# Attention phase: reload of the residual accumulator moved to the batch end, and the waits around the evacuation of the attention output bank trimmed

A Trainium2 kernel in raw Bass, reviewed for correctness before it was run.

## The reference

~~~python
import numpy as np
import jax
import jax.numpy as jnp
def _softmax(x, axis=-1):
    return jax.nn.softmax(x, axis=axis)
def _gelu(x):
    return jax.nn.gelu(x, approximate=True)
def _silu(x):
    return jax.nn.silu(x)
def _sigmoid(x):
    return jax.nn.sigmoid(x)
def _layernorm(x, axis=-1, eps=1e-05):
    m = jnp.mean(x, axis=axis, keepdims=True)
    v = jnp.var(x, axis=axis, keepdims=True)
    return (x - m) / jnp.sqrt(v + eps)
def _scatter_add(tgt, idx, src, axis=0):
    return tgt.at[idx].add(src)
def _segment_sum(src, seg, n):
    return jax.ops.segment_sum(src, seg, n)
kernel_name = 'mk_xattn_ffn_d1_seqx_r4_dea7b6'
def setup_inputs(seed: int=0):
    np.random.seed(seed)
    _w = jnp.asarray
    def _rec_inputs():
        import jax
        import jax.numpy as jnp
        _rk = jax.random.key(seed)
        x = 0.002226 + 0.9996 * jax.random.normal(jax.random.fold_in(_rk, 1), (4, 512, 256), jnp.float32)
        _lenS = 512 - jax.random.randint(jax.random.fold_in(_rk, 7), (4,), 0, max(1, 512 // 4) + 1, jnp.int32)
        _lenS2 = 1024 - jax.random.randint(jax.random.fold_in(_rk, 8), (4,), 0, max(1, 1024 // 4) + 1, jnp.int32)
        _ctx_1024P = jax.random.normal(jax.random.fold_in(_rk, 11), (4, 16, 256), jnp.float32)
        _ctx_1024c = jax.random.dirichlet(jax.random.fold_in(_rk, 511), 0.3 * jnp.ones((16,), jnp.float32), (4, 1024))
        _ctx_1024t = jnp.einsum('bsk,bkd->bsd', _ctx_1024c, _ctx_1024P)
        _ctx_1024t = _ctx_1024t * jax.lax.rsqrt(jnp.mean(jnp.square(_ctx_1024t)) + 1e-12) * 0.953939
        ctx_1024 = -7.10856e-05 + 0.999911 * (_ctx_1024t + 0.3 * jax.random.normal(jax.random.fold_in(_rk, 611), (4, 1024, 256), jnp.float32))
        return (x, ctx_1024)
    x, ctx_1024 = _rec_inputs()
    def _L0_xattn_setup():
        import jax, jax.numpy as jnp
        import numpy as np
        DIM = 256
        HEAD_DIM = 64
        NUM_HEADS = 8
        INNER = HEAD_DIM * NUM_HEADS
        ROT_DIM = HEAD_DIM
        ROPE_BASE = 10000.0
        EPS = 1e-05
        def layer_norm(x, g, b):
            mu = jnp.mean(x, axis=-1, keepdims=True)
            var = jnp.var(x, axis=-1, keepdims=True)
            return (x - mu) * jax.lax.rsqrt(var + EPS) * g + b
        def rope_rotate_k(k):
            n = k.shape[1]
            half = ROT_DIM // 2
            inv_freq = 1.0 / ROPE_BASE ** (jnp.arange(0, ROT_DIM, 2, dtype=jnp.float32) / ROT_DIM)
            theta = jnp.arange(n, dtype=jnp.float32)[:, None] * inv_freq[None, :]
            angles = jnp.concatenate([theta, theta], axis=-1)
            cos = jnp.cos(angles)[None, :, None, :].astype(k.dtype)
            sin = jnp.sin(angles)[None, :, None, :].astype(k.dtype)
            k_rope, k_pass = (k[..., :ROT_DIM], k[..., ROT_DIM:])
            neg_half = jnp.concatenate([-k_rope[..., half:], k_rope[..., :half]], axis=-1)
            k_rope = k_rope * cos + neg_half * sin
            return jnp.concatenate([k_rope, k_pass], axis=-1)
        key = jax.random.key(seed)
        ks = jax.random.split(key, 5)
        b, n, m = (8, 2048, 64)
        s = 1.0 / np.sqrt(DIM)
        return {'x': jax.random.normal(ks[0], (b, n, DIM), jnp.float32), 'latents': jax.random.normal(ks[1], (b, m, DIM), jnp.float32), 'gamma_x': jnp.ones((DIM,), jnp.float32), 'beta_x': jnp.zeros((DIM,), jnp.float32), 'gamma_l': jnp.ones((DIM,), jnp.float32), 'beta_l': jnp.zeros((DIM,), jnp.float32), 'Wq': jax.random.normal(ks[2], (DIM, INNER), jnp.float32) * s, 'Wkv': jax.random.normal(ks[3], (DIM, 2 * INNER), jnp.float32) * s, 'Wo': jax.random.normal(ks[4], (INNER, DIM), jnp.float32) * (1.0 / np.sqrt(INNER))}
    _L0_xattn_all = _L0_xattn_setup()
    _L0_xattn_in = {k: v for k, v in _L0_xattn_all.items() if k in ('gamma_x', 'beta_x', 'gamma_l', 'beta_l', 'Wq', 'Wkv', 'Wo')}
    del _L0_xattn_all
    def _L0_ffn_setup():
        import jax, jax.numpy as jnp
        import numpy as np
        BLOCK = 32
        W_BITS = 4
        ACT_BITS = 16
        def act_qdq(x):
            qmax = 2.0 ** (ACT_BITS - 1) - 1.0
            scale = jnp.maximum(jnp.max(jnp.abs(x)) / qmax, 1e-12)
            return jnp.clip(jnp.round(x / scale), -qmax - 1.0, qmax) * scale
        def fixed_qdq_u16(x):
            scale = 1.0 / 65536.0
            return jnp.clip(jnp.round(x / scale), 0.0, 65535.0) * scale
        def lpbq_dequant(w):
            O, I = w.shape
            qmax = 2.0 ** (W_BITS - 1) - 1.0
            wb = w.reshape(O, I // BLOCK, BLOCK)
            s = jnp.maximum(jnp.max(jnp.abs(wb), axis=-1, keepdims=True) / qmax, 1e-12)
            wq = jnp.clip(jnp.round(wb / s), -qmax - 1.0, qmax) * s
            return wq.reshape(O, I)
        key = jax.random.key(seed)
        k1, k2, k3, k4 = jax.random.split(key, 4)
        B, S, H, I = (2, 1024, 256, 768)
        x = jax.random.normal(k1, (B, S, H), jnp.float32)
        w_gate = jax.random.normal(k2, (I, H), jnp.float32) * 0.02
        w_up = jax.random.normal(k3, (I, H), jnp.float32) * 0.02
        w_down = jax.random.normal(k4, (H, I), jnp.float32) * 0.02
        return {'x': x, 'w_gate': w_gate, 'w_up': w_up, 'w_down': w_down}
    _L0_ffn_all = _L0_ffn_setup()
    _L0_ffn_in = {k: v for k, v in _L0_ffn_all.items() if k in ('w_gate', 'w_up', 'w_down')}
    del _L0_ffn_all
    return {'x': x, 'ctx_1024': ctx_1024, 'L0_xattn_gamma_x': _L0_xattn_in['gamma_x'], 'L0_xattn_beta_x': _L0_xattn_in['beta_x'], 'L0_xattn_gamma_l': _L0_xattn_in['gamma_l'], 'L0_xattn_beta_l': _L0_xattn_in['beta_l'], 'L0_xattn_Wq': _L0_xattn_in['Wq'], 'L0_xattn_Wkv': _L0_xattn_in['Wkv'], 'L0_xattn_Wo': _L0_xattn_in['Wo'], 'L0_ffn_w_gate': _L0_ffn_in['w_gate'], 'L0_ffn_w_up': _L0_ffn_in['w_up'], 'L0_ffn_w_down': _L0_ffn_in['w_down']}
def reference(x, ctx_1024, L0_xattn_gamma_x, L0_xattn_beta_x, L0_xattn_gamma_l, L0_xattn_beta_l, L0_xattn_Wq, L0_xattn_Wkv, L0_xattn_Wo, L0_ffn_w_gate, L0_ffn_w_up, L0_ffn_w_down):
    import jax
    import jax.numpy as jnp
    def _L0_xattn_ref(x, latents, gamma_x, beta_x, gamma_l, beta_l, Wq, Wkv, Wo):
        import jax, jax.numpy as jnp
        import numpy as np
        DIM = 256
        HEAD_DIM = 64
        NUM_HEADS = 8
        INNER = HEAD_DIM * NUM_HEADS
        ROT_DIM = HEAD_DIM
        ROPE_BASE = 10000.0
        EPS = 1e-05
        def layer_norm(x, g, b):
            mu = jnp.mean(x, axis=-1, keepdims=True)
            var = jnp.var(x, axis=-1, keepdims=True)
            return (x - mu) * jax.lax.rsqrt(var + EPS) * g + b
        def rope_rotate_k(k):
            n = k.shape[1]
            half = ROT_DIM // 2
            inv_freq = 1.0 / ROPE_BASE ** (jnp.arange(0, ROT_DIM, 2, dtype=jnp.float32) / ROT_DIM)
            theta = jnp.arange(n, dtype=jnp.float32)[:, None] * inv_freq[None, :]
            angles = jnp.concatenate([theta, theta], axis=-1)
            cos = jnp.cos(angles)[None, :, None, :].astype(k.dtype)
            sin = jnp.sin(angles)[None, :, None, :].astype(k.dtype)
            k_rope, k_pass = (k[..., :ROT_DIM], k[..., ROT_DIM:])
            neg_half = jnp.concatenate([-k_rope[..., half:], k_rope[..., :half]], axis=-1)
            k_rope = k_rope * cos + neg_half * sin
            return jnp.concatenate([k_rope, k_pass], axis=-1)
        b, n, _ = x.shape
        m = latents.shape[1]
        h, d = (NUM_HEADS, HEAD_DIM)
        scale = d ** (-0.5)
        xn = layer_norm(x, gamma_x, beta_x)
        ln = layer_norm(latents, gamma_l, beta_l)
        q = (ln @ Wq).reshape(b, m, h, d)
        kv_x = xn @ Wkv
        k_x, v_x = (kv_x[..., :INNER], kv_x[..., INNER:])
        kv_l = ln @ Wkv
        k_l, v_l = (kv_l[..., :INNER], kv_l[..., INNER:])
        k_x = k_x.reshape(b, n, h, d)
        v_x = v_x.reshape(b, n, h, d)
        k_x = rope_rotate_k(k_x)
        q = jnp.transpose(q, (0, 2, 1, 3)) * scale
        k_x = jnp.transpose(k_x, (0, 2, 1, 3))
        v_x = jnp.transpose(v_x, (0, 2, 1, 3))
        k_l = jnp.transpose(k_l.reshape(b, m, h, d), (0, 2, 1, 3))
        v_l = jnp.transpose(v_l.reshape(b, m, h, d), (0, 2, 1, 3))
        k = jnp.concatenate([k_x, k_l], axis=2)
        v = jnp.concatenate([v_x, v_l], axis=2)
        sim = jnp.einsum('bhid,bhjd->bhij', q, k)
        attn = jax.nn.softmax(sim, axis=-1)
        out = jnp.einsum('bhij,bhjd->bhid', attn, v)
        out = jnp.transpose(out, (0, 2, 1, 3)).reshape(b, m, INNER)
        return out @ Wo
    def _L0_ffn_ref(x, w_gate, w_up, w_down):
        import jax, jax.numpy as jnp
        import numpy as np
        BLOCK = 32
        W_BITS = 4
        ACT_BITS = 16
        def act_qdq(x):
            qmax = 2.0 ** (ACT_BITS - 1) - 1.0
            scale = jnp.maximum(jnp.max(jnp.abs(x)) / qmax, 1e-12)
            return jnp.clip(jnp.round(x / scale), -qmax - 1.0, qmax) * scale
        def fixed_qdq_u16(x):
            scale = 1.0 / 65536.0
            return jnp.clip(jnp.round(x / scale), 0.0, 65535.0) * scale
        def lpbq_dequant(w):
            O, I = w.shape
            qmax = 2.0 ** (W_BITS - 1) - 1.0
            wb = w.reshape(O, I // BLOCK, BLOCK)
            s = jnp.maximum(jnp.max(jnp.abs(wb), axis=-1, keepdims=True) / qmax, 1e-12)
            wq = jnp.clip(jnp.round(wb / s), -qmax - 1.0, qmax) * s
            return wq.reshape(O, I)
        x = act_qdq(x)
        up = act_qdq(x @ lpbq_dequant(w_up).T)
        gate = act_qdq(x @ lpbq_dequant(w_gate).T)
        sig = fixed_qdq_u16(jax.nn.sigmoid(gate))
        gate = act_qdq(gate * sig)
        o = act_qdq(gate * up)
        return o @ lpbq_dequant(w_down).T
    x = x + _L0_xattn_ref(ctx_1024, _layernorm(x, axis=-1), L0_xattn_gamma_x, L0_xattn_beta_x, L0_xattn_gamma_l, L0_xattn_beta_l, L0_xattn_Wq, L0_xattn_Wkv, L0_xattn_Wo)
    x = x + _L0_ffn_ref(_layernorm(x, axis=-1), L0_ffn_w_gate, L0_ffn_w_up, L0_ffn_w_down)
    return x
_drawn_inputs = setup_inputs
def setup_inputs(seed=0):
    import zlib
    import numpy as np
    out = dict(_drawn_inputs(seed))
    spreads = {'L0_xattn_gamma_x': (1.0, 0.2),
     'L0_xattn_beta_x': (0.0, 0.1),
     'L0_xattn_gamma_l': (1.0, 0.6),
     'L0_xattn_beta_l': (0.0, 0.1)}
    factors = {}
    for name, (base, spread) in spreads.items():
        noise = np.random.default_rng([zlib.crc32(name.encode()), seed]).standard_normal(out[name].shape)
        drawn = base * np.exp(spread * noise) if base else spread * noise
        out[name] = jnp.asarray(drawn.astype(out[name].dtype))
    for name, factor in factors.items():
        out[name] = (out[name] * factor).astype(out[name].dtype)
    return out
~~~

## The kernel before

This version passed the check below.

Parts that the change does not touch are left out, as marked.

~~~python
from contextlib import ExitStack
import concourse.bass as bass
from concourse import mybir
F32 = mybir.dt.float32
F32R = mybir.dt.float32r
ALU = mybir.AluOpType
ACT = mybir.ActivationFunctionType
AX = mybir.AxisListType
B, NQ, NC, D = 4, 512, 1024, 256
H, HD = 8, 64
INNER = H * HD
NK = NC + NQ
QT = NQ // 128
KT = NK // 128
PAIRS = H // 2
DK = D // 128
FF = 768
BLK = 32
EPS = 1e-5
SCALE = float(HD) ** -0.5
KC = KT // QT
def slot_jobs(l, last):
    p, fin = l // 2 + 1, (l - 3) // 2
    new = not (last and p >= PAIRS)
    s = [[[], [], []] for _ in range(QT)]
    if l % 2 == 0:
        if new and l == 6:
# ... lines 28 to 35 left out
    else:
# ... lines 37 to 40 left out
        if fin >= 0:
            s[1][2].append(("RB", fin, 0))
            s[2][1].append(("WO", fin, 0))
            s[2][2].append(("WO", fin, 1))
        if l == 5 and not last:
            s[3] = [[("LN", 0, 0)], [("LN", 0, 1)], []]
    return s
FIRST_JOBS = [("LN", g, k) for g in range(3) for k in range(DK)] + [
# ... lines 49 to 52 left out
JOBS_BEFORE = len(FIRST_JOBS) + count_jobs(range(0, 2), False)
JOBS_BATCH = count_jobs(range(2, 10), False)
assert JOBS_BEFORE % 2 == 0 and JOBS_BATCH % 2 == 0
def build_attention(nc, x, ctx_in, g_x, b_x, g_l, b_l, Wq, Wkv, Wo, cos, sin, eye, x1):
    with ExitStack() as st:
        def sb(name, shape, dt=F32):
            return st.enter_context(nc.sbuf_tensor(name, shape, dt))
        def ps(name, shape):
            return st.enter_context(nc.psum_tensor(name, shape, F32))
        def sem(name):
            return st.enter_context(nc.semaphore(name))
# ... lines 64 to 68 left out
        keys = [sb(f"keys{i}", [128, 2, NK], F32R) for i in range(2)]
        vals = [sb(f"vals{i}", [128, KT, 2, 2, HD], F32R) for i in range(2)]
        qs = [sb(f"qs{i}", [128, 2, 2, NQ], F32R) for i in range(2)]
        prob = [sb(f"prob{i}", [128, QT, NK]) for i in range(2)]
        pth = sb("pth", [128, 2, NQ], F32R)
        ptl = sb("ptl", [128, 2, NQ], F32R)
        parts = [sb(f"parts{i}", [128, 2, NQ], F32R) for i in range(2)]
        rot = sb("rot", [128, NQ])
        kcos = sb("kcos", [128, NQ])
        vt = sb("vt", [128, NQ])
        oc = sb("oc", [128, NQ])
        osum = sb("osum", [128, NQ])
        oh = sb("oh", [128, NQ], F32R)
        ol = sb("ol", [128, NQ], F32R)
        woh = sb("woh", [128, PAIRS, D], F32R)
        wol = sb("wol", [128, PAIRS, D], F32R)
        xacc = sb("xacc", [128, QT, D])
        tok = [sb(f"tok{i}", [128, QT, D]) for i in range(2)]
        fb = sb("fb", [128, NQ])
        cos_s = sb("cos_s", [128, NC])
        sin_s = sb("sin_s", [128, NC])
        ident = sb("ident", [128, 128])
        gb = sb("gb", [128, 2, 2, DK])
        stat = sb("stat", [128, QT, 6])
        mv = sb("mv", [128, 2, QT, 2])
        lnt = sb("lnt", [128, 6, QT])
        negh = sb("negh", [128, QT])
        nmax = sb("nmax", [128, 8])
        carry = sb("carry", [128, 2])
        sums = sb("sums", [128, 2, QT, 2])
        rinv = sb("rinv", [128, QT * 2])
        S = ps("S", [128, NK])
        PT = [ps(f"PT{i}", [128, NQ]) for i in range(2)]
        O = ps("O", [128, NQ])
        J = [ps(f"J{i}", [128, NQ]) for i in range(2)]
        const_in = sem("const_in")
        wo_in = sem("wo_in")
        negh_set = sem("negh_set")
        wqk_in, wv_in = sem("wqk_in"), sem("wv_in")
        wqk_hi, wv_hi = sem("wqk_hi"), sem("wv_hi")
        wqk_done, wv_done = sem("wqk_done"), sem("wv_done")
        wo_hi, wo_done = sem("wo_hi"), sem("wo_done")
        tok_in = [sem(f"tok_in{i}") for i in range(2)]
        stat_done, mv_done = sem("stat_done"), sem("mv_done")
        ln_step, tok_done = sem("ln_step"), sem("tok_done")
        xn_hi, xn_full, xn_done = sem("xn_hi"), sem("xn_full"), sem("xn_done")
        job_ready = sem("job_ready")
        job_done = [sem(f"job_done{i}") for i in range(2)]
        part_hi = sem("part_hi")
        rot_done, k_step = sem("rot_done"), sem("k_step")
        dealt = [sem(f"dealt{i}") for i in range(2)]
        v_hi = sem("v_hi")
        s_ready, max_done, exp_done = sem("s_ready"), sem("max_done"), sem("exp_done")
        t_ready, ph_done, pl_done, pv_done = sem("t_ready"), sem("ph_done"), sem("pl_done"), sem("pv_done")
        oc_done, os_done = sem("oc_done"), sem("os_done")
        rinv_done, rb_done = sem("rinv_done"), sem("rb_done")
        oh_done, ol_done = sem("oh_done"), sem("ol_done")
        xacc_in, x1_out = sem("xacc_in"), sem("x1_out")
        def wait(eng, s, value):
            if isinstance(value, int) and value <= 0:
                return
            eng.wait_ge(s, value)
        class Jobs:
            def __init__(self):
                self.at = 0
                self.turns_b = 0
            def take(self, b):
                c = self.at
                self.at += 1
                self.bank = (c % 2)
                self.n = c + JOBS_BATCH * b if not isinstance(b, int) else c
                self.turn = c // 2 + (JOBS_BATCH // 2) * b if not isinstance(b, int) else c // 2
                return self
        def program(eng, slot, first, batch_start=None, batch_end=None):
            jobs = Jobs()
            first(jobs)
            for l in range(0, 2):
                for qt in range(QT):
                    slot(0, l, qt, False, slot_jobs(l, False)[qt], jobs)
            assert jobs.at == JOBS_BEFORE
            with eng.Fori(0, B - 1) as b:
                if batch_start:
                    batch_start(b)
                for l in range(2, 10):
                    for qt in range(QT):
                        slot(b, l, qt, False, slot_jobs(l, False)[qt], jobs)
                if batch_end:
                    batch_end(b, jobs)
            jobs.at = JOBS_BEFORE + JOBS_BATCH * (B - 1)
            b = B - 1
            if batch_start:
                batch_start(b)
            for l in range(2, 10):
                for qt in range(QT):
                    slot(b, l, qt, True, slot_jobs(l, True)[qt], jobs)
            if batch_end:
                batch_end(b, jobs)
        def lin(b, per, const):
            return b * per + const
        def has_scores(l, last):
            return not (last and l >= H)
        def has_tiles(l, last):
            return l >= 1 and not (last and l > H)
        block = st.enter_context(nc.Block())
        @block.sync
        def _(sp):
            def load_tok(batch, grp):
                slot = grp % 2
                src = x[bass.ds(batch * QT, QT)] if grp == 0 else \
                    ctx_in[bass.ds(batch * (NC // 128) + (grp - 1) * QT, QT)]
                sp.dma_start(tok[slot][:, :, :], src.rearrange("t p d -> p t d")).then_inc(tok_in[slot], 16)
            def load_wqk(pn, p):
                wait(sp, wqk_done, pn)
                c = p % PAIRS * 128
                sp.dma_start(wraw[:, :, 0, :], Wq.rearrange("(k p) n -> p k n", p=128)[:, :, c:c + 128]).then_inc(wqk_in, 16)
                sp.dma_start(wraw[:, :, 1, :], Wkv.rearrange("(k p) n -> p k n", p=128)[:, :, c:c + 128]).then_inc(wqk_in, 16)
            def load_wv(pn, p):
                wait(sp, wv_done, pn)
                c = INNER + p % PAIRS * 128
                sp.dma_start(wraw[:, :, 2, :], Wkv.rearrange("(k p) n -> p k n", p=128)[:, :, c:c + 128]).then_inc(wv_in, 16)
            load_tok(0, 0)
            load_tok(0, 1)
            sp.dma_start(ident[:, :], eye).then_inc(const_in, 16)
            for i, (g, bt) in enumerate(((g_x, b_x), (g_l, b_l))):
                sp.dma_start(gb[:, i, 0, :], g.rearrange("(k p) -> p k", p=128), allow_slow_non_contiguous=True).then_inc(const_in, 16)
                sp.dma_start(gb[:, i, 1, :], bt.rearrange("(k p) -> p k", p=128), allow_slow_non_contiguous=True).then_inc(const_in, 16)
            load_wqk(0, 0)
            load_wv(0, 0)
            sp.dma_start(cos_s[:, :], cos).then_inc(const_in, 16)
            sp.dma_start(sin_s[:, :], sin).then_inc(const_in, 16)
            sp.dma_start(prob[0][:, 0, 0:PAIRS * D].rearrange("p (k n) -> p k n", k=PAIRS),
                         Wo.rearrange("(k p) n -> p k n", p=128)).then_inc(wo_in, 16)
            def job(b, l, last, k, j):
                kind, p, i = k
                if kind in "QK":
                    m = {("Q", 0): 0, ("K", 0): 1, ("K", 2): 2, ("K", 1): 3}[(kind, i)]
                    s = m % 2
                    if kind == "K" and i < 2:
                        wait(sp, k_step, lin(b, 4 * 2 * PAIRS, 4 * (2 * p + i + 1)))
                    else:
                        wait(sp, job_done[j.bank], j.turn + 1)
                    for h in range(2):
                        for t in range(2):
                            if kind == "Q":
                                sp.dma_start(qs[p % 2][64 * t:64 * t + 64, h, :, :].bitcast(F32),
                                             parts[s][64 * h:64 * h + 64, :, :].bitcast(F32)).then_inc(dealt[s], 16)
                            else:
                                sp.dma_start(keys[p % 2][64 * t:64 * t + 64, h, i * NQ:(i + 1) * NQ].bitcast(F32),
                                             parts[s][64 * h:64 * h + 64, t, :].bitcast(F32)).then_inc(dealt[s], 16)
                if kind == "LN" and p == 0 and i == DK - 1:
                    wait(sp, job_ready, j.n + 1)
                    nb = b + 1 if l is not None else 0
                    load_tok(nb, 2)
            def slot(b, l, qt, last, js, jobs):
                if qt == 0 and l % 2 == 1 and not (last and l // 2 + 2 >= PAIRS):
                    load_wqk(lin(b, PAIRS, l // 2 + 2), l // 2 + 2)
                if qt == 0 and l % 2 == 0 and not (last and l // 2 + 1 >= PAIRS):
                    load_wv(lin(b, PAIRS, l // 2 + 1), l // 2 + 1)
                for ks in js:
                    for k in ks:
                        job(b, l, last, k, jobs.take(b))
            def first(jobs):
                for k in FIRST_JOBS:
                    job(0, None, False, k, jobs.take(0))
                load_wqk(1, 1)
            def batch_start(b):
                wait(sp, x1_out, b * 16)
                sp.dma_start(xacc[:, :, :], x[bass.ds(b * QT, QT)].rearrange("t p d -> p t d")).then_inc(xacc_in, 16)
                if not isinstance(b, int):
                    wait(sp, s_ready, lin(b, 4 * H, 4 * 2 + 1))
                    load_tok(b + 1, 0)
                    load_tok(b + 1, 1)
            def batch_end(b, jobs):
                c = jobs.at - 1
                wait(sp, job_done[c % 2], (c // 2 + 1 + (JOBS_BATCH // 2) * b) if not isinstance(b, int) else c // 2 + 1)
                wait(sp, job_done[(c - 1) % 2], ((c - 1) // 2 + 1 + (JOBS_BATCH // 2) * b) if not isinstance(b, int) else (c - 1) // 2 + 1)
                sp.dma_start(x1[bass.ds(b * QT, QT)].rearrange("t p d -> p t d"), xacc[:, :, :]).then_inc(x1_out, 16)
            program(sp, slot, first, batch_start, batch_end)
            sp.wait_ge(x1_out, 16 * B)
        @block.tensor
        def _(pe):
            def three(out, lh, ll, rh, rl, n=DK):
                steps = [(a, c, k) for k in range(n) for a, c in ((lh, rh), (ll, rh), (lh, rl))]
                for i, (a, c, k) in enumerate(steps):
                    mm = pe.matmul(out, a(k), c(k), start=i == 0, stop=i == len(steps) - 1)
                return mm
            def job(b, l, k, j):
                kind, p, i = k
                wait(pe, job_done[j.bank], j.turn)
                out = J[j.bank]
                if kind == "LN":
                    nb = b + 1 if l is not None else 0
                    wait(pe, tok_done, nb * 3 + p + 1)
                    for t in range(QT):
                        mm = pe.transpose(out[:, t * 128:(t + 1) * 128], tok[p % 2][:, t, i * 128:(i + 1) * 128], ident[:, :])
                elif kind in "QKV":
                    pn = lin(b, PAIRS, p)
                    w = {"Q": 0, "K": 1, "V": 2}[kind]
                    wait(pe, wv_done if kind == "V" else wqk_done, pn + 1)
                    nb = b + p // PAIRS
                    grp = {"Q": 1, "K": (2, 3, 1)[i], "V": 3}[kind]
                    wait(pe, xn_done, nb * (3 * DK) + DK * grp)
                    c = NC if kind == "Q" else i * NQ
                    mm = three(out[:, :], lambda k: wh[:, k, w, :], lambda k: wl[:, k, w, :],
                               lambda k: xnh[:, k, c:c + NQ], lambda k: xnl[:, k, c:c + NQ])
                elif kind == "VT":
                    wait(pe, job_done[v_bank[0]], v_turn[0])
                    for t in range(4):
                        mm = pe.transpose(out[:, t * 128:(t + 1) * 128], vt[:, t * 128:(t + 1) * 128], ident[:, :])
                elif kind == "RB":
                    wait(pe, rb_done, lin(b, PAIRS, p + 1))
                    for t in range(QT):
                        mm = pe.transpose(out[:, t * 128:(t + 1) * 128], oc[:, t * 128:(t + 1) * 128], ident[:, :])
                elif kind == "WO":
                    wait(pe, ol_done, lin(b, PAIRS, p + 1))
                    for t in range(2):
                        qt = 2 * i + t
                        mm = three(out[:, t * D:(t + 1) * D], lambda k: oh[:, qt * 128:(qt + 1) * 128],
                                   lambda k: ol[:, qt * 128:(qt + 1) * 128],
                                   lambda k: woh[:, p % PAIRS, :], lambda k: wol[:, p % PAIRS, :], 1)
                if kind == "V":
                    v_bank[0], v_turn[0] = j.bank, j.turn + 1
                mm.then_inc(job_ready, 1)
            v_bank, v_turn = [0], [0]
            def values(g, c, kt, h, par):
                wait(pe, pl_done, c + 1)
                if kt == 0:
                    wait(pe, os_done, g)
                v = vals[par][:, kt, h, :, :].rearrange("p a d -> p (a d)")
                pe.matmul(O[:, :], v, pth[:, kt % 2, :], start=kt == 0, stop=False)
                pe.matmul(O[:, :], v, ptl[:, kt % 2, :], start=False, stop=kt == KT - 1).then_inc(pv_done, 1)
            def slot(b, l, qt, last, js, jobs):
                if has_scores(l, last):
                    par, h = l // 2 % 2, l % 2
                    t = lin(b, 4 * H, 4 * l + qt)
                    if qt == 0 and h == 0:
                        for s in range(2):
                            wait(pe, dealt[s], lin(b, 64 * 2 * PAIRS, 64 * 2 * (l // 2 + 1)))
                    wait(pe, exp_done, t)
                    for c in range(NK // 512):
                        for part in range(2):
                            mm = pe.matmul(S[:, c * 512:(c + 1) * 512], qs[par][:, h, part, qt * 128:(qt + 1) * 128],
                                           keys[par][:, h, c * 512:(c + 1) * 512], start=part == 0, stop=part == 1)
                    mm.then_inc(s_ready, 1)
                pl = l - 1
                for k in range(KC):
                    kt = KC * qt + k
                    if has_tiles(l, last):
                        c = lin(b, KT * H, KT * pl + kt)
                        if qt == 0 and k == 0:
                            wait(pe, exp_done, lin(b, 4 * H, 4 * l))
                        wait(pe, pl_done, c - 1)
                        for q in range(QT):
                            mm = pe.transpose(PT[kt % 2][:, q * 128:(q + 1) * 128],
                                              prob[pl % 2][:, q, kt * 128:(kt + 1) * 128], ident[:, :])
                        mm.then_inc(t_ready, 1)
                    if kt > 0:
                        vl, vkt = pl, kt - 1
                    else:
                        vl, vkt = pl - 1, KT - 1
                    if vl >= 0 and not (last and vl >= H):
                        g = lin(b, H, vl)
                        values(g, lin(b, KT * H, KT * vl + vkt), vkt, vl % 2, vl // 2 % 2)
                    for kk in js[k]:
                        job(b, l, kk, jobs.take(b))
            def first(jobs):
                wait(pe, const_in, 16 * 7)
                for k in FIRST_JOBS:
                    job(0, None, k, jobs.take(0))
            program(pe, slot, first)
        @block.scalar
        def _(act):
            def split_wqk(pn):
                wait(act, wqk_in, 32 * (pn + 1))
                nc.scalar.activation(wh[:, :, 0:2, :], wraw[:, :, 0:2, :], ACT.Copy).then_inc(wqk_hi, 1)
            def split_wv(pn):
                wait(act, wv_in, 16 * (pn + 1))
                nc.scalar.activation(wh[:, :, 2, :], wraw[:, :, 2, :], ACT.Copy).then_inc(wv_hi, 1)
            def job(b, l, k, j):
                kind, p, i = k
                src = J[j.bank]
                if kind == "LN":
                    nb = b + 1 if l is not None else 0
                    wait(act, job_ready, j.n + 1)
                    g = 1 if p == 0 else 0
                    col = NC if p == 0 else (p - 1) * NQ
                    nc.scalar.activation(xnh[:, i, col:col + NQ], src[:, :], ACT.Identity, scale=gb[:, g, 0, i:i + 1],
                                         bias=gb[:, g, 1, i:i + 1]).then_inc(xn_hi, 1)
                elif kind == "Q" or (kind == "K" and i == 2):
                    wait(act, job_ready, j.n + 1)
                    m = 0 if kind == "Q" else 2
                    wait(act, dealt[0], lin(b, 64 * 2 * PAIRS, 64 * (2 * p + m // 2)))
                    nc.scalar.activation(parts[0][:, 0, :], src[:, :], ACT.Copy,
                                         scale=SCALE if kind == "Q" else 1.0).then_inc(part_hi, 1)
                elif kind == "K":
                    wait(act, job_ready, j.n + 1)
                    wait(act, k_step, lin(b, 4 * 2 * PAIRS, 4 * (2 * p + i)))
                    for q in range(4):
                        o = q ^ 1
                        mm = nc.scalar.activation(rot[32 * q:32 * q + 32, :], src[32 * o:32 * o + 32, :], ACT.Copy)
                    mm.then_inc(rot_done, 1)
                elif kind == "V":
                    wait(act, job_ready, j.n + 1)
                    nc.scalar.activation(vt[:, :], src[:, :], ACT.Copy).then_inc(job_done[j.bank], 1)
                elif kind == "VT":
                    wait(act, job_ready, j.n + 1)
                    nc.scalar.activation(vals[p % 2][:, 4 * i:4 * i + 4, :, 0, :],
                                         src[:, :].rearrange("p (k h d) -> p k h d", k=4, h=2), ACT.Copy).then_inc(v_hi, 1)
                elif kind == "RB":
                    wait(act, job_done[j.bank], j.turn + 1)
                    nc.scalar.activation(oh[:, :], osum[:, :], ACT.Copy).then_inc(oh_done, 1)
            def leading(b, c, kt):
                wait(act, t_ready, c + 1)
                wait(act, pv_done, c - 1)
                nc.scalar.activation(pth[:, kt % 2, :], PT[kt % 2][:, :], ACT.Copy).then_inc(ph_done, 1)
            def slot(b, l, qt, last, js, jobs):
                for k in range(KC):
                    kt = KC * qt + k
                    if has_tiles(l, last):
                        leading(b, lin(b, KT * H, KT * (l - 1) + kt), kt)
                    if qt == 0 and k == 0 and l >= 2:
                        g = lin(b, H, l - 2)
                        h = l % 2
                        wait(act, pv_done, lin(b, KT * H, KT * (l - 1)))
                        wait(act, os_done, g)
                        nc.scalar.activation(oc[64 * h:64 * h + 64, :], O[64 - 64 * h:128 - 64 * h, :], ACT.Copy).then_inc(oc_done, 1)
                    for kk in js[k]:
                        job(b, l, kk, jobs.take(b))
                    if k == 1 and has_scores(l, last):
                        t = lin(b, 4 * H, 4 * l + qt)
                        wait(act, max_done, t + 1)
                        nc.scalar.activation(prob[l % 2][:, qt, :], S[:, :], ACT.Exp, bias=nmax[:, (4 * l + qt) % 8:(4 * l + qt) % 8 + 1],
                                             accum_out=sums[:, l // 2 % 2, qt, l % 2:l % 2 + 1]).then_inc(exp_done, 1)
                if qt == 1 and l % 2 == 1 and not (last and l // 2 + 2 >= PAIRS):
                    split_wqk(lin(b, PAIRS, l // 2 + 2))
                if qt == 1 and l % 2 == 0 and not (last and l // 2 + 1 >= PAIRS):
                    split_wv(lin(b, PAIRS, l // 2 + 1))
            def first(jobs):
                wait(act, const_in, 16 * 7)
                split_wqk(0)
                split_wv(0)
                wait(act, wo_in, 16)
                nc.scalar.activation(woh[:, :, :], prob[0][:, 0, 0:PAIRS * D].rearrange("p (k n) -> p k n", k=PAIRS),
                                     ACT.Copy).then_inc(wo_hi, 1)
                for k in FIRST_JOBS:
                    job(0, None, k, jobs.take(0))
                wait(act, wo_done, 1)
                wait(act, job_ready, len(FIRST_JOBS))
                split_wqk(1)
            program(act, slot, first)
        @block.vector
        def _(dve):
            def stats(batch, grp):
                s = grp % 2
                n = batch * 3 + grp
                turns = batch * (2 if s == 0 else 1) + (grp // 2)
                wait(dve, tok_in[s], (turns + 1) * 16)
                wait(dve, mv_done, n)
                for t in range(QT):
                    mm = dve.bn_stats(stat[:, t, :], tok[s][:, t, :])
                mm.then_inc(stat_done, 1)
                wait(dve, stat_done, n + 1)
                dve.memset(carry[:, 0:1], 0.0)
                for t in range(QT):
                    mm = dve.bn_aggr(mv[:, s, t, :], stat[:, t, :])
                mm.then_inc(mv_done, 1)
            def job(b, l, k, j):
                kind, p, i = k
                src = J[j.bank]
                done = job_done[j.bank]
                if kind == "LN":
                    nb = b + 1 if l is not None else 0
                    n = nb * (3 * DK) + DK * p + i
                    g = 1 if p == 0 else 0
                    wait(dve, xn_hi, n + 1)
                    wait(dve, xn_done, n)
                    dve.tensor_scalar(fb[:, :], src[:, :], gb[:, g, 0, i:i + 1], gb[:, g, 1, i:i + 1],
                                      ALU.mult, ALU.add).then_inc(done, 1)
                elif kind == "Q":
                    wait(dve, part_hi, lin(b, 2 * PAIRS, 2 * p + 1))
                    dve.scalar_tensor_tensor(parts[0][:, 1, :], src[:, :], SCALE, parts[0][:, 0, :].bitcast(F32),
                                             ALU.mult, ALU.subtract).then_inc(done, 1)
                elif kind == "K" and i == 2:
                    wait(dve, part_hi, lin(b, 2 * PAIRS, 2 * p + 2))
                    dve.tensor_tensor(parts[0][:, 1, :], src[:, :], parts[0][:, 0, :].bitcast(F32),
                                      ALU.subtract).then_inc(done, 1)
                elif kind == "K":
                    wait(dve, rot_done, lin(b, 2 * PAIRS, 2 * p + i + 1))
                    dve.tensor_tensor(kcos[:, :], src[:, :], cos_s[:, i * NQ:(i + 1) * NQ], ALU.mult).then_inc(done, 1)
                elif kind == "VT":
                    wait(dve, v_hi, lin(b, 3 * PAIRS, 3 * p + i + 1))
                    v = vals[p % 2]
                    dve.tensor_tensor(v[:, 4 * i:4 * i + 4, :, 1, :], src[:, :].rearrange("p (k h d) -> p k h d", k=4, h=2),
                                      v[:, 4 * i:4 * i + 4, :, 0, :].bitcast(F32), ALU.subtract).then_inc(done, 1)
                elif kind == "RB":
                    wait(dve, job_ready, j.n + 1)
                    dve.tensor_tensor(osum[:, :], src[:, :], osum[:, :], ALU.mult).then_inc(done, 1)
                elif kind == "WO":
                    wait(dve, job_ready, j.n + 1)
                    if p == 0:
                        wait(dve, xacc_in, lin(b, 16, 16))
                    dve.tensor_tensor(xacc[:, 2 * i:2 * i + 2, :], src[:, :].rearrange("p (t d) -> p t d", t=2),
                                      xacc[:, 2 * i:2 * i + 2, :], ALU.add).then_inc(done, 1)
            def slot(b, l, qt, last, js, jobs):
                if has_scores(l, last):
                    t = lin(b, 4 * H, 4 * l + qt)
                    c = (4 * l + qt) % 8
                    wait(dve, s_ready, t + 1)
                    dve.tensor_reduce(nmax[:, c:c + 1], S[:, :], AX.X, ALU.max, negate=True).then_inc(max_done, 1)
                for k in range(KC):
                    kt = KC * qt + k
                    if has_tiles(l, last):
                        c = lin(b, KT * H, KT * (l - 1) + kt)
                        wait(dve, ph_done, c + 1)
                        dve.tensor_tensor(ptl[:, kt % 2, :], PT[kt % 2][:, :], pth[:, kt % 2, :].bitcast(F32),
                                          ALU.subtract).then_inc(pl_done, 1)
                    if qt == 0 and k == 0 and l >= 2:
                        h = l % 2
                        wait(dve, oc_done, lin(b, H, l - 1))
                        dve.tensor_tensor(osum[64 * h:64 * h + 64, :], O[64 * h:64 * h + 64, :], oc[64 * h:64 * h + 64, :],
                                          ALU.add).then_inc(os_done, 1)
                        if h == 1:
                            p = (l - 3) // 2
                            wait(dve, exp_done, lin(b, 4 * H, 4 * (l - 1)))
                            dve.reciprocal(rinv[:, :], sums[:, p % 2, :, :].rearrange("p q h -> p (q h)")).then_inc(rinv_done, 1)
                    for kk in js[k]:
                        job(b, l, kk, jobs.take(b))
                if not last:
                    if (l, qt) == (3, 3):
                        stats(b + 1, 0)
                    if (l, qt) == (4, 1):
                        stats(b + 1, 1)
                    if (l, qt) == (6, 0):
                        stats(b + 1, 2)
            def first(jobs):
                stats(0, 0)
                stats(0, 1)
                wait(dve, const_in, 16 * 7)
                for k in FIRST_JOBS:
                    if k == ("LN", 1, 0):
                        stats(0, 2)
                    job(0, None, k, jobs.take(0))
            program(dve, slot, first)
        @block.gpsimd
        def _(pool):
            STEPS = 11
            def carrier():
                pool.tensor_tensor(carry[:, 1:2], negh[:, 0:1], negh[:, 0:1], ALU.mult)
            def norm(batch, grp):
                s = grp % 2
                n0 = batch * STEPS + (0, 7, 9)[grp]
                var = mv[:, s, :, 1]
                ve, r1, w, w2, w3, r2 = (lnt[:, i, :] for i in range(6))
                wait(pool, mv_done, batch * 3 + grp + 1)
                wait(pool, tok_done, batch * 3 + grp)
                carrier()
                pool.tensor_scalar(ve, var, EPS, None, ALU.add).then_inc(ln_step, 1)
# ... lines 526 to 542 left out
                carrier()
                for t in range(QT):
                    mm = pool.tensor_scalar(tok[s][:, t, :], tok[s][:, t, :], mv[:, s, t, 0:1], r[:, t:t + 1],
                                            ALU.subtract, ALU.mult)
# ... lines 547 to 553 left out
            def job(b, l, k, j):
                kind, p, i = k
                if kind == "LN":
                    nb = b + 1 if l is not None else 0
                    col = NC if p == 0 else (p - 1) * NQ
                    wait(pool, job_done[j.bank], j.turn + 1)
# ... lines 560 to 577 left out
            def slot(b, l, qt, last, js, jobs):
                if qt == 0 and l >= 2 and l % 2 == 1:
                    wait(pool, os_done, lin(b, H, l - 1))
                    wait(pool, rinv_done, lin(b, PAIRS, (l - 1) // 2))
                    carrier()
                    pool.tensor_copy(oc[:, :].rearrange("p (a d) -> p a d", d=HD),
                                     rinv[:, :].unsqueeze(2).to_broadcast([128, 2 * QT, HD])).then_inc(rb_done, 1)
                for ks in js:
                    for k in ks:
                        job(b, l, k, jobs.take(b))
                if qt == 1 and l % 2 == 1 and not (last and l // 2 + 2 >= PAIRS):
                    split_wqk(lin(b, PAIRS, l // 2 + 2))
                if qt == 1 and l % 2 == 0 and not (last and l // 2 + 1 >= PAIRS):
                    split_wv(lin(b, PAIRS, l // 2 + 1))
                if not last:
                    if (l, qt) == (3, 3):
                        norm(b + 1, 0)
# ... lines 595 to 615 left out
MAGIC = 1.5 * 2.0 ** 23
QMAX = 32767.0
NT = B * NQ // 128
TOK = B * NQ
OT = FF // 128
NW = 2 * OT * D + DK * FF
def build_ffn(nc, x1, Wg, Wu, Wd, eye, out):
    with ExitStack() as st:
        def sb(name, shape, dt=F32):
            return st.enter_context(nc.sbuf_tensor("f_" + name, shape, dt))
        def sem(name):
            return st.enter_context(nc.semaphore("f_" + name))
# ... lines 628 to 632 left out
        U = sb("U", [128, OT * TOK])
        G = sb("G", [128, OT * TOK])
# ... lines 635 to 652 left out
        bank = [st.enter_context(nc.psum_tensor(f"f_bank{i}", [128, 512], F32)) for i in range(6)]
        mrow = st.enter_context(nc.psum_tensor("f_mrow", [128, 512], F32))
        mcol = st.enter_context(nc.psum_tensor("f_mcol", [128, 512], F32))
# ... lines 656 to 673 left out
        Y = G[:, 0:NT * D]
        WT_J = [("WT", i) for i in range(9)]
        YT_J = [("YT", i) for i in range(DK * TOK // 512)]
        GU_J = [("GU", g, o, n) for g in range(2) for o in range(OT) for n in range(TOK // 512)]
        DN_J = [("DN", i) for i in range(TOK // 256)]
        ALL = WT_J + YT_J + GU_J + DN_J
# ... lines 680 to 684 left out
        Y_, GATE, UP, GS, OO = range(5)
# ... lines 686 to 938 left out
_INS = ["x", "ctx_1024", "L0_xattn_gamma_x", "L0_xattn_beta_x", "L0_xattn_gamma_l", "L0_xattn_beta_l",
        "L0_xattn_Wq", "L0_xattn_Wkv", "L0_xattn_Wo", "L0_ffn_w_gate", "L0_ffn_w_up", "L0_ffn_w_down"]
def kernel(**inputs):
# ... lines 942 to 949 left out
    arrays["in_cos"] = np.tile(np.cos(theta), (4, 1)).astype(np.float32)
    arrays["in_sin"] = np.concatenate([-np.sin(theta), np.sin(theta)] * 2, 0).astype(np.float32)
    arrays["in_eye"] = np.eye(128, dtype=np.float32)
    ap = {n: nc.dram_tensor(n, a.shape, F32, kind="ExternalInput").ap() for n, a in arrays.items()}
    out = nc.dram_tensor("out", (B, NQ, D), F32, kind="ExternalOutput").ap()
    x1 = nc.dram_tensor("x1", (NT, 128, D), F32, kind="Internal").ap()
# ... lines 956 to 964 left out
~~~

## The change

The residual tile `xacc` is now loaded by one helper, `load_xacc`. Batch 0 is prefetched in `first`, and each later batch is fetched in `batch_end` once the previous batch's `x1` store has completed, so `batch_start` on the sync engine only handles the token loads. On the scalar engine the copy of half of bank `O` into `oc` drops its separate wait on `os_done`. That order already follows from `pv_done`, because the tensor engine waits on `os_done` before it starts a head's value matmuls.

~~~diff
--- before.py
+++ after.py
@@ -185,8 +185,10 @@
             def load_wv(pn, p):
                 wait(sp, wv_done, pn)
                 c = INNER + p % PAIRS * 128
                 sp.dma_start(wraw[:, :, 2, :], Wkv.rearrange("(k p) n -> p k n", p=128)[:, :, c:c + 128]).then_inc(wv_in, 16)
+            def load_xacc(batch):
+                sp.dma_start(xacc[:, :, :], x[bass.ds(batch * QT, QT)].rearrange("t p d -> p t d")).then_inc(xacc_in, 16)
             load_tok(0, 0)
             load_tok(0, 1)
             sp.dma_start(ident[:, :], eye).then_inc(const_in, 16)
             for i, (g, bt) in enumerate(((g_x, b_x), (g_l, b_l))):
@@ -230,11 +232,10 @@
             def first(jobs):
                 for k in FIRST_JOBS:
                     job(0, None, False, k, jobs.take(0))
                 load_wqk(1, 1)
+                load_xacc(0)
             def batch_start(b):
-                wait(sp, x1_out, b * 16)
-                sp.dma_start(xacc[:, :, :], x[bass.ds(b * QT, QT)].rearrange("t p d -> p t d")).then_inc(xacc_in, 16)
                 if not isinstance(b, int):
                     wait(sp, s_ready, lin(b, 4 * H, 4 * 2 + 1))
                     load_tok(b + 1, 0)
                     load_tok(b + 1, 1)
@@ -242,8 +243,11 @@
                 c = jobs.at - 1
                 wait(sp, job_done[c % 2], (c // 2 + 1 + (JOBS_BATCH // 2) * b) if not isinstance(b, int) else c // 2 + 1)
                 wait(sp, job_done[(c - 1) % 2], ((c - 1) // 2 + 1 + (JOBS_BATCH // 2) * b) if not isinstance(b, int) else (c - 1) // 2 + 1)
                 sp.dma_start(x1[bass.ds(b * QT, QT)].rearrange("t p d -> p t d"), xacc[:, :, :]).then_inc(x1_out, 16)
+                if not isinstance(b, int):
+                    sp.wait_ge(x1_out, b * 16 + 16)
+                    load_xacc(b + 1)
             program(sp, slot, first, batch_start, batch_end)
             sp.wait_ge(x1_out, 16 * B)
         @block.tensor
         def _(pe):
@@ -386,12 +390,10 @@
                     kt = KC * qt + k
                     if has_tiles(l, last):
                         leading(b, lin(b, KT * H, KT * (l - 1) + kt), kt)
                     if qt == 0 and k == 0 and l >= 2:
-                        g = lin(b, H, l - 2)
                         h = l % 2
                         wait(act, pv_done, lin(b, KT * H, KT * (l - 1)))
-                        wait(act, os_done, g)
                         nc.scalar.activation(oc[64 * h:64 * h + 64, :], O[64 - 64 * h:128 - 64 * h, :], ACT.Copy).then_inc(oc_done, 1)
                     for kk in js[k]:
                         job(b, l, kk, jobs.take(b))
                     if k == 1 and has_scores(l, last):
~~~

## The check

The check is the build for the chip, then a run in the instruction-level simulator with its race detector on. The run must end, and the outputs must be finite and agree with the reference within bounds. The ways it can end:

A. it passes
B. a data race: two accesses to the same memory (SBUF, PSUM or DRAM) that nothing orders, a PSUM bank conflict among them
C. a semaphore race: a wait that different increments can meet, or an increment or clear that is not ordered with a wait and can change what the wait sees
D. deadlock or hang: instructions wait on each other for ever, whether the build finds the cycle, the simulator stops, or the run times out
E. NaN or inf turns up in an output or on the way
F. wrong values: finite, but they differ from the reference by more than the check allows
G. a read of memory that was never written or still holds another tile's data, or an access out of bounds
H. the build refuses the kernel: no space, an operand or instruction that the hardware rules do not allow, or a check of the builder such as low-precision accumulation
I. the chip stops the program with an error

## The review, before the run

**Removed `wait(act, os_done, g)`.** This is the place that deserves the least trust. The old wait asked for `os_done >= 8b + l-2`, meaning every earlier head's add into `osum` was finished. The wait that stays is `wait(act, pv_done, lin(b, KT * H, KT * (l - 1)))`, which needs the last value matmul of head `l-2`. Before that head's first matmul the tensor engine executes `if kt == 0: wait(pe, os_done, g)` with `g = lin(b, H, vl)` and `vl = l-2`. This is the same threshold, so the vector add of head `l-3` precedes the PE matmuls, then `pv_done`, then the ACT copy.

Batch seam: at `l=9` the PE starts `vl=8` with `os_done >= 8b+8`. That is the old threshold for `l=2` of the next batch. At `l=2` of batch 0 the old threshold was 0.

**Bank `O`.**
- The ACT read follows the previous DVE read through the chain above.
- The DVE read of the same head waits on `oc_done`.
- The next PE write waits on `os_done >= 8b + l-1`. No two engines meet in the bank.

**Buffer `oc`.** Its users are the ACT half write, the DVE half read, the Pool full overwrite and the PE transpose in `RB`.
- Pool waits for `os_done >= 8b + l-1`, so both halves have been consumed.
- PE `RB` waits on `rb_done`, DVE `RB` on `job_ready`, and ACT `RB` on `job_done[j.bank] >= j.turn + 1`.
- ACT runs `RB` in `s[1][2]` of each odd `l >= 3`, before its next `oc` write at even `l`, or at `l=2` of the next batch after `l=9`.
- At odd `l` the ACT write goes to partitions 64–127, while the DVE read of the preceding head used 0–63.

**Other ordering that wait could have lent.**
- `sums`: DVE's reciprocal precedes the later exp writes through `max_done` and `RB`.
- `osum`: the ACT `RB` read has its own `job_done` wait.
- `pth`, `prob`, `vt`, `rot` and `vals` use `pv_done`, `t_ready`, `job_ready` or `k_step`. None uses `os_done`.
- `g` has no other use in the ACT `slot`, so no name is left undefined.

**`xacc` counts.** `load_xacc(0)` gives 16. `Fori(0, B - 1)` has three trips, and each trip's `batch_end` loads `b+1`, giving 32, 48 and 64. The final `batch_end` has integer `b` and loads nothing. DVE waits for `lin(b, 16, 16)`, which is 16, 32, 48 and 64. Every batch is loaded once, and batch indices 1 to 3 stay in bounds.

**`xacc` reuse.**
- Before the store, SP waits for the last two jobs, one per `J` bank, which covers every `WO` add.
- After the store it executes `sp.wait_ge(x1_out, b * 16 + 16)` and only then overwrites `xacc`.
- DVE touches the new contents at `WO` with `p == 0`, behind `xacc_in`.
- The early load of batch 0 goes into a dedicated tensor with no earlier user.

**Semaphore races.** At most one `xacc_in` DMA is in flight. Load `b` was observed by DVE, whose jobs SP awaited before load `b+1`. `x1_out` likewise has one store in flight. The last store is met by `sp.wait_ge(x1_out, 16 * B)`.

**Deadlock.** SP used to wait for the same `x1_out` value at the start of the next trip, directly after the point where it waits now. The order of SP's blocking waits is unchanged. In `first`, the new DMA follows `load_wqk(1, 1)` and adds no wait. On ACT a wait was only removed.

**Build.** The slice `bass.ds(batch * QT, QT)` with `b + 1` is the form `load_tok(b + 1, 0)` already uses. A wait value of `b * 16 + 16` has the same form as `lin`. An empty `batch_start` for an integer `b` is legal Python.

**Numerics, shapes and dtypes.** Unchanged.

Chances: A 93%, B 3%, C 1.5%, D 1%, E 0.2%, F 0.5%, G 0.3%, H 0.4%, I 0.1%.

Forecast: A

## The result

The version passed the check.

## Which parts matter

Each of these was run through the same check:

- the change without its part at lines 234 to 236 (from `def batch_start(b):`) of the kernel before: failed with a data race ("RaceCondition: Single-core race (core 0) / WRITE(xacc) without proper synchronization with prior op WRITE(xacc) that updates xacc_in to 32, but this WRITE only waited on xacc_in >= 16. Both are SDMA packets (numbered per (queue, engine) ring, over the whole run, in the order their producers registered them): prior is packets on HWDGE queue of SP (qSPDynamicHW) engines 0,1,2,3,4,5,6,7,8,9,10,11,12,13,14,15 (#132 on engine 0); current is packets on HWDGE queue of SP (qSPDynamicHW) engines 0,1,2,3,4,5,6,7,8,9,10,11,12,13,14,15 (#133 on engine 0): same ring ")
- the change without its part at lines 246 to 246 (from `program(sp, slot, first, batch_start, batch_end)`) of the kernel before: deadlocked ("DeadlockException: Deadlock detected! / simulate(): machine quiescent with 18 timeline(s) still parked — deadlock: /   core 0 I-1160: parked on DeviceAcquire { device: Engine { engine: PE, component: WAIT_STAGE }, role: OTHER, parts: DeviceParts { mask: 65535, mode: 0 } }")

## Why

The moved load holds because every trip has exactly one load, one store and one wait between them.

**Count of `xacc_in`.** `load_xacc(0)` in `first` brings the semaphore to 16. `Fori(0, B - 1)` has three trips, and each `batch_end` runs `load_xacc(b + 1)`, giving 32, 48 and 64. The vector engine waits with `wait(dve, xacc_in, lin(b, 16, 16))`, which is 16, 32, 48 and 64. The last `batch_end` has an integer `b` and loads nothing.

**One load site per batch.** The run without the part at `def batch_start(b):` kept the old load there while `batch_end` also loaded. The printed numbers fit this count, in which the added `load_xacc(0)` is left out as well:
- The load in `batch_start(0)` gives 16.
- The load at the end of trip 0 gives 32.
- The load in the next `batch_start` follows with no new wait that covers it, because its `x1_out` value of 16 has already been met.

The tool reports this: the prior write "updates xacc_in to 32, but this WRITE only waited on xacc_in >= 16". The 16 is what the vector engine had observed in batch 0. Both packets are on the same ring, and that did not order them. In the new version, SP waits for the last job of each `J` bank before the next load. Those jobs lie behind the vector engine's wait for the previous load.

**The load at the batch end is needed.** In code order, the load that brings `xacc_in` to 32 stands in SP's `batch_end` of trip 0. The vector wait for 32 stands in trip 1, at the first `WO` job with `p == 0`. That job is in `l = 3`, since `fin` is 0 there. With the part at line 246 left out, only the 16 from `first` is ever issued, so the vector engine waits for an increment that no code makes. SP then cannot pass the `job_done` waits of that trip's `batch_end`. The run deadlocked with 18 timelines parked. The one printed line names the PE, so the vector wait as the root is read from the code.

**Store against reload.** The store reads `xacc`, and `sp.wait_ge(x1_out, b * 16 + 16)` stands between it and `load_xacc(b + 1)`. Without that wait no semaphore would order the reload after the store's reads. Leaving out only this wait was not run.

**Removed `os_done` wait.** ACT still has `wait(act, pv_done, lin(b, KT * H, KT * (l - 1)))`, which needs the last value matmul of head `l - 2`. Earlier in PE's program, `if kt == 0: wait(pe, os_done, g)` with `g = lin(b, H, vl)` and `vl = l - 2` required the same value that ACT used to wait for. So the vector add of the earlier head precedes those matmuls, and they precede the copy into `oc`. The same PE wait protects bank `O`. A smaller threshold on PE's wait would have broken this proof, and a smaller one on ACT's wait would have let the copy read `O` before the head's last value matmul. Neither case was run.

The passing run shows that the whole change holds under the race detector. It does not isolate the removed `os_done` wait, and it does not show whether the earlier prefetch saves any time.

## On a chip

No run on a chip is shown, so agreement there and any gain in time remain open. The reload relies on waiting for the store's full completion increment, which is the ordering the Trainium skill's page "DMA: Bandwidth & Descriptors" gives a kernel author; that page also says that a shared queue does not order two DMAs.

## The review in hindsight

The review was right. The deciding step for the removed wait was setting the two thresholds side by side: PE's `wait(pe, os_done, g)` with `vl = l-2` "is the same threshold" as the one taken from ACT. It then checked the batch seam at `vl=8` as well.

For the reload, the deciding step was the count "Every batch is loaded once", with 16, 32, 48 and 64 on both sides. The two runs with a part left out broke that count in opposite directions. A second load site gave a race on `xacc`, and a missing load gave a deadlock. The review's remark that SP awaited the jobs which had observed load `b` is the ordering that the race report found missing.

## What to carry to other kernels

When a load moves from the start of a trip to the end of the one before, count its increments against its waits over the prologue, every trip and the last batch. Here one load site too many raced, and one too few deadlocked. Two DMAs on one ring that write the same bytes of a tile still need a wait between them that covers the first one's completion, as the race report says of two packets on the "same ring"; there a wait on `x1_out` stood between them and did not cover it. Before dropping a wait as redundant, find the remaining wait whose producer was itself held to the same threshold, and check it at the loop seam.
